# A change to a kernel

A Trainium2 kernel in raw Bass. Each change is traced through the code before it is run; then its result is given, and at the end why.

## The inputs

From the reference program:

~~~python
kernel_name = 'mk_hybrid_d1_jaxref_r8_59cd37'
~~~

The reference program's inputs, by name, type and shape:

~~~text
L0_attn_a_resid: float32 [16, 256, 128]
L0_attn_a_norm_w: float32 [128]
L0_attn_a_skip_w: float32 [256, 128]
L0_attn_a_in_w: float32 [256, 128]
L0_attn_a_conv_w: float32 [256, 1, 4]
L0_attn_a_conv_b: float32 [256]
L0_attn_a_wd1: float32 [64, 256]
L0_attn_a_wd2: float32 [256, 64]
L0_attn_a_wd2_b: float32 [256]
L0_attn_a_wb: float32 [16, 256]
L0_attn_a_wc: float32 [16, 256]
L0_attn_a_A_log: float32 [256, 16]
L0_attn_a_W_D: float32 [256]
L0_attn_a_out_w: float32 [128, 256]
L0_attn_b_W: float32 [400, 128]
L0_ffn_wqkv: float32 [2, 128, 1536]
L0_ffn_q_scale: float32 [2, 64]
L0_ffn_k_scale: float32 [2, 64]
L0_ffn_wo: float32 [2, 512, 128]
L0_ffn_ln_g: float32 [2, 128]
L0_ffn_ln_b: float32 [2, 128]
L0_ffn_w1: float32 [2, 128, 682]
L0_ffn_b1: float32 [2, 682]
L0_ffn_w2: float32 [2, 341, 128]
L0_ffn_b2: float32 [2, 128]
~~~

## The kernel

This version passes the check below. Parts that the changes do not touch are left out, as marked.

~~~python
from contextlib import ExitStack
import concourse.bass as bass
from concourse import mybir
P = 128
F32 = mybir.dt.float32
BF16 = mybir.dt.bfloat16
ALU = mybir.AluOpType
ACT = mybir.ActivationFunctionType
AX = mybir.AxisListType
NSEQ, L, D = 16, 256, 128
T = L // P
E, NS, DD, CONV = 256, 16, 64, 4
EC = E // P
GN = 2
NG = NS // GN
H, DH, W = 8, 64, 64
INNER = H * DH
HID = int(D * 4 * 2 / 3)
HC = (HID + P - 1) // P
HR = [min(P, HID - c * P) for c in range(HC)]
PH, PS = 16, 8
PG = PH // 4
LN_EPS = 1e-5
AHEAD = 2
LN_PARTS = 2
LN_PART = NSEQ // LN_PARTS
CALLS = 2
class Stream:
    def __init__(self, sem, steps):
        self.sem, self.steps = sem, steps
        self.index = {s: n for n, s in enumerate(steps)}
        assert len(self.index) == len(steps)
        self.at = 0
        self.credit = AHEAD * len(steps)
    def __call__(self, i, step):
        return (i + (AHEAD - 1)) * len(self.steps) + (self.index[step] + 1)
    def all(self, i):
        return (i + AHEAD) * len(self.steps)
    def done(self, step):
        assert self.steps[self.at % len(self.steps)] == step, (self.steps[self.at % len(self.steps)], step)
        self.at += 1
        return self.sem, 1
class Stages:
    def __init__(self, new_sem, name, order, stages):
        self.order = order.split()
        self.stage = {s: n for n, st in enumerate(stages) for s in st.split()}
        self.streams = [Stream(new_sem(f"{name}_{n}"), mine) if mine else None for n, mine in
                        enumerate([[s for s in self.order if self.stage[s] == n] for n in range(len(stages))])]
    def at(self, i, step):
        stream = self.streams[self.stage[step]]
        return stream.sem, stream(i, step)
    def done(self, step):
        return self.streams[self.stage[step]].done(step)
def run_windows(eng, stages, step, count):
    n = 1 + max(stages.stage.values())
    def window(k, parity, live):
        for s in stages.order:
            lag = stages.stage[s]
            if lag in live:
                step(s, k - lag, (parity - lag) % 2)
    odd = (count - n + 1) % 2
    for k in range(1, n + odd):
        window(k, k % 2, range(min(k, n)))
    with eng.Fori(0, (count - n + 1) // 2) as p:
        for b in range(2):
            window(2 * p + (n + odd + b), (n + odd + b) % 2, range(n))
    for k in range(count + 1, count + n):
        window(k, k % 2, range(k - count, n))
F_STAGES = [
# ... lines 70 to 74 left out
F_ORDER = {
# ... lines 76 to 80 left out
    "pool": "rn0 vv rv qb0 rn1 qb1 zb"}
P_STAGES = [
    "zc xT xTe g abs min exp ln lg cum hg hi r1 mid mid2 lo hgT he v vc q0 qc0 q1 qc1 k0 kc0 k1 kc1",
    "bc00 e00 s00 ab00 u00 m00 rm00 p00 pT00 pe00 o00 bc01 e01 s01 ab01 u01 m01 rm01 p01 pT01 pe01 o01 "
    "bc02 e02 s02 ab02 u02 m02 rm02 p02 pT02 pe02 o02 bc03 e03 s03 ab03 u03 m03 rm03 p03 pT03 pe03 o03 "
    "bc10 e10 s10 ab10 u10 m10 rm10 p10 pT10 pe10 o10 bc11 e11 s11 ab11 u11 m11 rm11 p11 pT11 pe11 o11 "
    "bc12 e12 s12 ab12 u12 m12 rm12 p12 pT12 pe12 o12 bc13 e13 s13 ab13 u13 m13 rm13 p13 pT13 pe13 o13 rn "
    "y x"]
P_ORDER = {
    "dve": "zc u00 m00 rm00 u01 m01 u02 m02 rm01 pe00 min u03 rm02 pe01 m03 lg cum rm03 hg hi u10 pe02 m10 he "
        "rm10 u11 vc r1 pe03 m11 rm11 u12 m12 pe10 u13 rm12 pe11 m13 mid mid2 rm13 pe12 kc0 pe13 lo kc1 rn y",
    "pe": "bc00 s00 xT bc01 s01 bc02 g s02 bc03 s03 bc10 pT00 s10 o00 pT01 s11 o01 pT02 hgT bc11 s12 pT03 v "
        "bc12 s13 o02 o03 pT10 bc13 q0 pT11 o10 q1 pT12 o11 k0 pT13 o12 k1 o13",
    "act": "e00 ab00 e01 xTe ab01 e02 p00 ab02 abs e03 ab03 p01 exp ln ab10 p02 e10 ab11 p03 e11 ab12 e12 p10 "
        "ab13 p11 e13 qc0 p12 qc1 p13",
    "pool": "x"}
M_STAGES = [
    "sq me rr xr xT xTe xe pad skip gate cv0 cv1 cv2 cv3 xs u bc ue hi r1 mid mid2 lo z abs exp ln pos "
    "delta xx dx",
    "bc0 a0 c0 bx0 h0 hc0 y0 bc1 a1 c1 bx1 h1 hc1 y1 bc2 a2 c2 bx2 h2 hc2 y2 bc3 a3 c3 bx3 h3 hc3 y3 bc4 "
    "a4 c4 bx4 h4 hc4 y4 bc5 a5 c5 bx5 h5 hc5 y5 bc6 a6 c6 bx6 h6 hc6 y6 bc7 a7 c7 bx7 h7 hc7 y7 ys yg "
    "out x"]
M_ORDER = {
# ... lines 104 to 108 left out
def run_layers(eng, stages, step, count):
    n = 1 + max(stages.stage.values())
    assert n == 3 and count % 2 == 0
    def window(k, parity, live, layer_of):
        for s in stages.order:
            lag = stages.stage[s]
            if lag in live:
                layer = layer_of(lag)
                step(s, layer, k - lag - layer * count, (parity - lag) % 2)
    for k in (1, 2):
        window(k, k % 2, range(k), lambda lag: 0)
    for layer in range(2):
        with eng.Fori(0, (count - 2) // 2) as p:
            for b in (1, 0):
                window(2 * p + (layer * count + 4 - b), b, range(n), lambda lag: layer)
        if layer == 0:
            for k in (count + 1, count + 2):
                window(k, k % 2, range(n), lambda lag: int(k - lag > count))
    for k in (2 * count + 1, 2 * count + 2):
        window(k, k % 2, range(k - 2 * count, n), lambda lag: 1)
def build(nc, ins, out):
    with ExitStack() as ctx:
        def sb(name, shape, dt=F32):
            return ctx.enter_context(nc.sbuf_tensor(name, shape, dt))
        m_ctx = ExitStack()
        def m_sb(name, shape, dt=F32):
            return m_ctx.enter_context(nc.sbuf_tensor(name, shape, dt))
        def sem(name):
            return ctx.enter_context(nc.semaphore(name))
        bank = [ctx.enter_context(nc.psum_tensor(f"bank{n}", [P, 512], F32)) for n in range(2)]
        pair = [ctx.enter_context(nc.psum_tensor(f"pair{n}", [P, 1024], F32)) for n in range(3)]
        X = sb("X", [P, NSEQ, L])
        Z = sb("Z", [P, NSEQ, L])
        ident = sb("ident", [P, P])
# ... lines 143 to 159 left out
        const_set = sem("const_set")
# ... lines 161 to 189 left out
        f_last_loaded = sem("f_last_loaded")
        f_table = sem("f_table")
        zeroed = sem("zeroed")
        x_done = sem("x_done")
        pw = dict(wqk=sb("p_wqk", [P, 2, PG, P]), wv=sb("p_wv", [P, D]), wg=sb("p_wg", [P, PH]))
        consts += [(t[:], "p_" + n) for n, t in pw.items()]
        p_v = sb("p_v", [P, 2, T, PH, PS + 1])
        p_g3 = sb("p_g3", [96, 2, L], BF16)
        m_sq = m_sb("m_sq", [P, T, P])
        m_ss = m_sb("m_ss", [P, T])
        m_rr = m_sb("m_rr", [P, T])
        m_xr = m_sb("m_xr", [P, T, P])
        m_xT = m_sb("m_xT", [P, L])
# ... lines 203 to 250 left out
        p_qT = sb("p_qT", [P, 2, PH, L])
        p_kT = sb("p_kT", [P, 2, PG, L])
# ... lines 253 to 257 left out
        p_a = sb("p_a", [P, 2, 4, L])
        p_s = sb("p_s", [P, 2, 4, L])
        p_m = sb("p_m", [P, 2, 4])
        p_rm = sb("p_rm", [P, 2, 4])
        p_p = sb("p_p", [P, 2, 4, L])
        p_pT = sb("p_pT", [P, 2, 8, P])
        p_rn = sb("p_rn", [P, T, PH])
        p_y = sb("p_y", [P, T, PH, PS])
        pe_p, act_p, dve_p, pool_p = (Stages(sem, "p_" + e, P_ORDER[e], P_STAGES) for e in ("pe", "act", "dve", "pool"))
        def credit(eng, *streams):
            for s in streams:
                for t in s.streams if isinstance(s, Stages) else [s]:
                    if t:
                        eng.sem_inc(t.sem, t.credit)
        def half(t, k):
            return t[:, 512 * k:512 * k + 512]
# ... lines 274 to 279 left out
        def m_bcast(g, k):
            return half(pair[1 + g % 2], k).rearrange("p (n l) -> p n l", n=GN)
        def seq(t, i):
            return t[:, i - 1, :]
        def tiles(ap):
            return ap.rearrange("p (t d) -> p t d", t=T)
        def m_before(stages, i, step, g, back):
            return stages.at(i if g >= back else i - 1, f"{step}{(g - back) % NG}")
        M_LAST = NG - 1
        def m_pe(pe, s, i, b):
            k, g = s.rstrip("0123456789"), int("0" + s[len(s.rstrip("0123456789")):])
            if s == "xT":
                pe.wait_ge(*dve_m.at(i, "xr"))
                pe.wait_ge(*dve_m.at(i - 1, "lo"))
                for t in range(T):
                    mm = nc.tensor.transpose(m_xT_ps[:, t * P:t * P + P], m_xr[:, t, :], ident[:])
            elif s == "xe" or s == "skip":
                pe.wait_ge(*act_m.at(i, "xTe"))
                pe.wait_ge(*(dve_m.at(i - 1, "pos") if s == "xe" else act_m.at(i - 1, "gate")))
                o, w = (m_xe_ps, mw["in_w"]) if s == "xe" else (m_sk_ps, mw["skip_w"])
                for c in range(EC):
# ... lines 301 to 311 left out
            elif k == "bc":
                pe.wait_ge(*dve_m.at(i, "lo"))
                pe.wait_ge(*m_before(dve_m, i, "bx", g, 2))
                pe.wait_ge(*m_before(act_m, i, "c", g, 2))
# ... lines 316 to 333 left out
        def m_act(act, s, i, b, z_at):
            k, g = s.rstrip("0123456789"), int("0" + s[len(s.rstrip("0123456789")):])
            if s == "sq":
                act.wait_ge(*pool_m.at(i - 1, "rr"))
                for t in range(T):
                    op = nc.scalar.activation(m_sq[:, t, :], tiles(seq(Z, z_at))[:, t, :], ACT.Square,
                                              accum_out=m_ss[:, t:t + 1])
            elif s == "xTe":
                act.wait_ge(*pe_m.at(i, "xT"))
                op = nc.scalar.activation(m_xT[:], m_xT_ps, ACT.Copy, scale=mw["norm_w"][:])
            elif s == "pad":
                act.wait_ge(*pe_m.at(i, "xe"))
                act.wait_ge(*dve_m.at(i - 1, "cv3"))
                op = nc.scalar.activation(m_pad[:, :, CONV - 1:], m_xe_ps, ACT.Copy)
            elif s == "gate":
                act.wait_ge(*pe_m.at(i, "skip"))
                act.wait_ge(*dve_m.at(i - 2, "yg"))
                op = nc.scalar.activation(m_gate[:, b], m_sk_ps, ACT.Silu)
            elif s == "xs":
                act.wait_ge(*dve_m.at(i, "cv3"))
                act.wait_ge(*dve_m.at(i - 2, "ys"))
                op = nc.scalar.activation(m_xs[:, b], m_xc[:, 1], ACT.Silu)
            elif s == "abs":
                act.wait_ge(*pe_m.at(i, "z"))
                for c in range(EC):
                    op = nc.scalar.activation(m_t[:, 0, c, :], m_xe_ps[:, c, :], ACT.Abs, bias=mw["wd2_b"][:, c:c + 1])
            elif s == "exp":
                act.wait_ge(*act_m.at(i, "abs"))
                op = nc.scalar.activation(m_t[:, 1], m_t[:, 0], ACT.Exp, scale=-1.0)
            elif s == "ln":
                act.wait_ge(*act_m.at(i, "exp"))
                act.wait_ge(*dve_m.at(i - 1, "delta"))
                op = nc.scalar.activation(m_t[:, 2], m_t[:, 1], ACT.Ln, bias=ones[:, 0:1])
            elif k == "a":
                act.wait_ge(const_set, 13)
                act.wait_ge(*dve_m.at(i, "delta"))
                act.wait_ge(*m_before(dve_m, i, "h", g, 2))
                for n in range(GN):
                    for c in range(EC):
                        op = nc.scalar.activation(m_a[:, g % 2, n, c, 1:L], m_delta[:, b, c, 1:L], ACT.Exp,
                                                  scale=m_A[:, c, g * GN + n:g * GN + n + 1])
            elif k == "c":
                act.wait_ge(*pe_m.at(i, f"bc{g}"))
                act.wait_ge(*m_before(pool_m, i, "hc", g, 2))
                op = nc.scalar.activation(m_c[:, g % 2], m_bcast(g, 1), ACT.Copy)
            op.then_inc(*act_m.done(s))
        def m_dve(dve, s, i, b, z_at):
            k, g = s.rstrip("0123456789"), int("0" + s[len(s.rstrip("0123456789")):])
            if s == "xr":
                dve.wait_ge(*pool_m.at(i, "rr"))
                dve.wait_ge(*pe_m.at(i - 1, "xT"))
                for t in range(T):
                    op = nc.vector.tensor_scalar(m_xr[:, t, :], tiles(seq(Z, z_at))[:, t, :], m_rr[:, t:t + 1],
# ... lines 387 to 408 left out
            elif s == "r1":
                dve.wait_ge(*dve_m.at(i, "hi"))
                op = nc.vector.tensor_tensor(m_r[:, 0], m_bc_ps, m_bc[0:32, b], ALU.subtract)
            elif s == "mid":
                dve.wait_ge(*dve_m.at(i, "r1"))
                op = nc.vector.tensor_copy(m_mid[:], m_r[:, 0])
            elif s == "mid2":
                dve.wait_ge(*dve_m.at(i, "r1"))
                op = nc.vector.tensor_copy(m_bc[32:64, b], m_r[:, 0])
            elif s == "lo":
                dve.wait_ge(*dve_m.at(i, "mid"))
                op = nc.vector.tensor_tensor(m_bc[64:96, b], m_r[:, 0], m_mid[:], ALU.subtract)
            elif s == "pos":
                dve.wait_ge(*act_m.at(i, "abs"))
                for c in range(EC):
                    op = nc.vector.tensor_scalar(m_pos[:, c, :], m_xe_ps[:, c, :], mw["wd2_b"][:, c:c + 1], 0.0,
                                                 ALU.add, ALU.max)
            elif s == "delta":
                dve.wait_ge(*dve_m.at(i, "pos"))
                dve.wait_ge(*act_m.at(i, "ln"))
                dve.wait_ge(*act_m.at(i - 2, f"a{M_LAST}"))
                op = nc.vector.tensor_tensor(m_delta[:, b], m_pos[:], m_t[:, 2], ALU.add)
# ... lines 431 to 457 left out
        def m_pool(pool, s, i, b, z_at):
            k, g = s.rstrip("0123456789"), int("0" + s[len(s.rstrip("0123456789")):])
            if s == "me":
                pool.wait_ge(*act_m.at(i, "sq"))
                pool.wait_ge(*dve_m.at(i - 1, "xr"))
                op = nc.gpsimd.tensor_tensor(m_rr[:], m_ss[:], eps_sum[:], ALU.add)
            elif s == "rr":
                pool.wait_ge(*pool_m.at(i, "me"))
                op = nc.gpsimd.tensor_tensor(m_rr[:], m_rr[:], mhalf[:, 0:T], ALU.pow)
            elif s == "xx":
                pool.wait_ge(*dve_m.at(i - 2, "x"))
                op = nc.gpsimd.tensor_tensor(m_xx[:, b], seq(X, z_at), seq(Z, z_at), ALU.add)
            elif s == "dx":
                pool.wait_ge(*dve_m.at(i, "delta"))
                pool.wait_ge(*dve_m.at(i - 2, f"bx{M_LAST}"))
                op = nc.gpsimd.tensor_tensor(m_dx[:, b], m_delta[:, b], m_xs[:, b], ALU.mult)
            elif k == "hc":
                pool.wait_ge(*dve_m.at(i, f"h{g}"))
                pool.wait_ge(*act_m.at(i, f"c{g}"))
                pool.wait_ge(*m_before(pe_m, i, "y", g, 2))
                for n in range(GN):
                    op = nc.gpsimd.tensor_tensor(m_hc[:, g % 2, n], m_h[:, g % 2, n],
                                                 m_c[:, g % 2, n].unsqueeze(1).broadcast_to([P, EC, L]), ALU.mult)
            op.then_inc(*pool_m.done(s))
        def ln_dve(dve, k, ready):
            dve.wait_ge(*ready)
            for i in range(NSEQ):
                for t in range(T):
                    op = nc.vector.bn_stats(lst[:, i, t, :], tiles(X[:, i, :])[:, t, :])
                op.then_inc(ln_stats, 1)
            for half_ in range(LN_PARTS):
                dve.wait_ge(ln_stats, k * NSEQ + (half_ + 1) * LN_PART)
                for i in range(half_ * LN_PART, (half_ + 1) * LN_PART):
                    for t in range(T):
                        op = nc.vector.bn_aggr(lmv[:, i, t, :], lst[:, i, t, :])
                op.then_inc(ln_moments, 1)
            for half_ in range(LN_PARTS):
                q = slice(half_ * LN_PART, (half_ + 1) * LN_PART)
                x, z = (v[:, q, :].rearrange("p i (t d) -> p (i t) d", t=T) for v in (X, Z))
                wide = [P, LN_PART * T, D]
                dve.wait_ge(ln_moments, k * LN_PARTS + half_ + 1)
                nc.vector.tensor_tensor(z, x, lmv[:, q, :, 0].rearrange("p i t -> p (i t)").unsqueeze(2)
                                        .broadcast_to(wide), ALU.subtract).then_inc(ln_centred, 1)
                dve.wait_ge(ln_centred, k * LN_PARTS + half_ + 1)
                dve.wait_ge(ln_rstd, k * LN_PARTS + half_ + 1)
                nc.vector.tensor_tensor(z, z, lrs[:, q, :].rearrange("p i t -> p (i t)").unsqueeze(2)
                                        .broadcast_to(wide), ALU.mult).then_inc(ln_z, LN_PART)
        def ln_pool(pool, k):
            for half_ in range(LN_PARTS):
                q = slice(half_ * LN_PART, (half_ + 1) * LN_PART)
                pool.wait_ge(ln_moments, k * LN_PARTS + half_ + 1)
                nc.gpsimd.tensor_tensor(lve[:, q, :], lmv[:, q, :, 1], eps[:].rearrange("p (i t) -> p i t", t=T),
                                        ALU.add).then_inc(ln_var, 1)
                pool.wait_ge(ln_var, k * LN_PARTS + half_ + 1)
                nc.gpsimd.tensor_tensor(lrs[:, q, :].rearrange("p i t -> p (i t)"),
                                        lve[:, q, :].rearrange("p i t -> p (i t)"),
                                        mhalf[:, 0:LN_PART * T], ALU.pow).then_inc(ln_rstd, 1)
        QK = pair[0][:].rearrange("p (x h d) -> p (x h) d", x=2, h=H)
        SC = pair[1][:].rearrange("p (j k) -> p j k", j=4)
        PT_PS = half(pair[2], 0)
        O_PS = half(pair[2], 1)
        KEYS = [(0, P), (P - W, L)]
        def slot(h):
            return (h % 2) * 2 + (h // 2) % 2
        def part_before(t, g):
            return (f"{t}{g - 1}" if g else f"{t - 1}1", 0) if (t, g) != (0, 0) else ("11", 1)
# ... lines 524 to 627 left out
        def f_act(act, s, i, b):
            k, a = s.rstrip("0123456789"), [int(x) for x in s[len(s.rstrip("0123456789")):]]
            if k == "sq":
                t, = a
                act.wait_ge(*pe_f.at(i, f"qk{t}"))
                act.wait_ge(*(dve_f.at(i, "ss0") if t else dve_f.at(i - 1, "ss1")))
                op = nc.scalar.activation(f_sq[:], pair[0][:], ACT.Square)
            elif k == "ve":
                t, = a
                act.wait_ge(*pe_f.at(i, f"v{t}"))
                act.wait_ge(*pe_f.at(i - 2, "o11"))
                op = nc.scalar.activation(f_v[:, b, t, :, 0:DH], bank[0][:].rearrange("p (h d) -> p h d", h=H), ACT.Copy)
            elif k == "Te":
                t, x = a
                act.wait_ge(*pe_f.at(i, f"T{t}{x}"))
                act.wait_ge(*pe_f.at(i - 2, "s11"))
                T_PS = bank[0][:].rearrange("p (c k) -> p c k", c=4)
                if x:
                    op = nc.scalar.activation(f_kT[:, b, :, t * P:t * P + P], T_PS, ACT.Copy)
                else:
                    for e in range(2):
                        r = slice(DH * e, DH * e + DH)
                        op = nc.scalar.activation(
                            f_qT[r, b].rearrange("p (c e) l -> p c e l", e=2)[:, :, e, t * P:t * P + P], T_PS[r], ACT.Copy)
            elif k == "p":
                t, g = a
                k0, k1 = KEYS[t]
                act.wait_ge(*dve_f.at(i, f"nm{t}{g}"))
                act.wait_ge(*(pe_f.at(i, f"pT{t}0{t}") if g else pe_f.at(i - 1, f"pT{t}1{t}")))
                for j in range(4):
                    op = nc.scalar.activation(f_p[:, t, j, k0:k1], SC[:, j, k0:k1], ACT.Exp, bias=f_nm[:, g, j:j + 1])
            elif k == "pe":
                t, g, y = a
                act.wait_ge(*pe_f.at(i, "pT" + s[2:]))
                act.wait_ge(*(pe_f.at(i, f"o0{g}") if t else pe_f.at(i - 1, f"o1{g}")))
                op = nc.scalar.activation(f_pT[:, g, 4 * y:4 * y + 4, :], PT_PS.rearrange("p (c k) -> p c k", c=4), ACT.Copy)
            elif k == "oe":
                t, = a
                act.wait_ge(*pe_f.at(i, f"oT{t}"))
                act.wait_ge(*pe_f.at(i - 1, "wo"))
                op = nc.scalar.activation(f_oT[:, :, t * P:t * P + P], bank[1][:].rearrange("p (c k) -> p c k", c=4), ACT.Copy)
            elif s == "hb":
                act.wait_ge(*pe_f.at(i, "sh"))
                nc.scalar.activation(f_hb[:, :, 64:128], bank[1][:, 0:128].rearrange("p (t d) -> p t d", t=T), ACT.Copy)
                op = nc.scalar.activation(f_hb[:, :, 0:64], tiles(f_z1[:])[:, :, 0:64], ACT.Copy)
            elif s == "he":
                act.wait_ge(*pe_f.at(i, "hnT"))
                op = nc.scalar.activation(f_hnT[:], bank[1][:, 0:L], ACT.Identity, bias=fw["lb"][:], scale=fw["lg"][:])
            elif s == "g0" or s == "g1":
                act.wait_ge(*pe_f.at(i, "w1a" if s == "g0" else "w1b"))
                for n, c in ((0, 0), (1, 1)) if s == "g0" else ((0, 2),):
                    op = nc.scalar.activation(f_g[0:HR[c], c, :], bank[1][0:HR[c], n * L:n * L + L], ACT.Gelu,
                                              bias=fw["b1"][0:HR[c], 1, c:c + 1])
            op.then_inc(*act_f.done(s))
# ... lines 682 to 694 left out
        def f_dve(dve, s, i, b, z_at, n):
# ... lines 696 to 776 left out
            elif s == "u0" or s == "u1":
                dve.wait_ge(*(act_f.at(i, "g1") if s == "u1" else pe_f.at(i, "w1c")))
                for n, c in ((0, 0), (1, 1)) if s == "u0" else ((1, 2),):
                    r = HR[c]
# ... lines 781 to 788 left out
        def f_pool(pool, s, i, b):
            k, a = s.rstrip("0123456789"), [int(x) for x in s[len(s.rstrip("0123456789")):]]
            if k == "rn":
                t, = a
                pool.wait_ge(*dve_f.at(i, f"cl{t}"))
                pool.wait_ge(*(dve_f.at(i, "kn0") if t else dve_f.at(i - 1, "kn1")))
                op = nc.gpsimd.tensor_tensor(f_rn[:], f_cs[:], mhalf[:], ALU.pow)
            elif k == "qb":
# ... lines 797 to 812 left out
                pool.wait_ge(*dve_f.at(i, "z1"))
                pool.wait_ge(*dve_f.at(i - 1, "z2"))
                op = nc.gpsimd.tensor_tensor(tiles(f_zb[:]), tiles(f_z1[:]),
                                             fw["b2"][:].unsqueeze(1).broadcast_to([P, T, D]), ALU.add)
            op.then_inc(*pool_f.done(s))
        def p_head(g, j):
            return 4 * (2 * (g // 2) + j % 2) + 2 * (g % 2) + j // 2
        def p_before(stages, i, step, t, g, back):
            n = PG * t + g - back
            return stages.at(i if n >= 0 else i - 1, f"{step}{n % (T * PG) // PG}{n % PG}")
        P_LAST = f"{T - 1}{PG - 1}"
        def p_pe(pe, s, i, b):
            k, a = s.rstrip("0123456789"), [int(x) for x in s[len(s.rstrip("0123456789")):]]
            if s == "xT":
                pe.wait_ge(*dve_p.at(i, "zc"))
                pe.wait_ge(*dve_p.at(i - 1, "kc1"))
                for t in range(T):
                    mm = nc.tensor.transpose(bank[0][:, t * P:t * P + P], p_zc[:, t * P:t * P + P], ident[:])
            elif s == "g":
                pe.wait_ge(*act_p.at(i, "xTe"))
                mm = nc.tensor.matmul(bank[0][0:PH, 0:L], pw["wg"][:], p_xT[:], start=True, stop=True)
            elif s == "hgT":
                pe.wait_ge(*dve_p.at(i, "hg"))
                for t in range(T):
                    mm = nc.tensor.matmul(bank[0][:, t * PH:t * PH + PH], p_hg[:, t * P:t * P + P], ident[0:PH, 0:PH],
                                          start=True, stop=True)
            elif s == "v":
                pe.wait_ge(*dve_p.at(i, "he"))
                for t in range(T):
                    mm = nc.tensor.matmul(bank[0][:, t * P:t * P + P], p_xT[:, t * P:t * P + P], pw["wv"][:],
                                          start=True, stop=True)
            elif k == "q" or k == "k":
                y, = a
                pe.wait_ge(*{"q0": dve_p.at(i, "vc"), "q1": act_p.at(i, "qc0"), "k0": act_p.at(i, "qc1"),
                             "k1": dve_p.at(i, "kc0")}[s])
                for g in range(2):
                    mm = nc.tensor.matmul(bank[0][:, g * L:g * L + L], pw["wqk"][:, "qk".index(k), 2 * y + g, :], p_xT[:],
                                          start=True, stop=True)
            elif k == "bc":
                t, g = a
                n = P * (t + 1)
                pe.wait_ge(*dve_p.at(i, "lo"))
                pe.wait_ge(*p_before(act_p, i, "e", t, g, 1))
                for j in range(4):
# ... lines 857 to 860 left out
            elif k == "s":
                t, g = a
                n = P * (t + 1)
                pe.wait_ge(*dve_p.at(i, "kc1"))
                pe.wait_ge(*p_before(act_p, i, "ab", t, g, 1))
                for j in (0, 2, 1, 3):
                    h = p_head(g, j)
                    mm = nc.tensor.matmul(pair[1][:, j * L:j * L + n], p_qT[:, b, h, t * P:t * P + P],
                                          p_kT[:, b, h // 4, 0:n], start=True, stop=True)
            elif k == "pT":
                t, g = a
                pe.wait_ge(*act_p.at(i, f"p{t}{g}"))
                pe.wait_ge(*p_before(dve_p, i, "pe", t, g, 1))
                for j in range(4):
                    for y in range(t + 1):
                        mm = nc.tensor.transpose(pair[2][:, (4 * y + j) * P:(4 * y + j) * P + P],
                                                 p_p[:, g % 2, j, y * P:y * P + P], ident[:])
            elif k == "o":
                t, g = a
                pe.wait_ge(*dve_p.at(i, f"pe{t}{g}"))
                if (t, g) == (0, 0):
                    pe.wait_ge(*dve_p.at(i - 1, "y"))
                for j in range(4):
                    h = p_head(g, j)
                    for y in range(t + 1):
                        mm = nc.tensor.matmul(bank[1][:, (t * PH + h) * (PS + 1):(t * PH + h + 1) * (PS + 1)],
                                              p_pT[:, g % 2, 4 * y + j, :], p_v[:, b, y, h, :], start=y == 0, stop=y == t)
            mm.then_inc(*pe_p.done(s))
        def p_act(act, s, i, b):
            k, a = s.rstrip("0123456789"), [int(x) for x in s[len(s.rstrip("0123456789")):]]
            if s == "xTe":
                act.wait_ge(*pe_p.at(i, "xT"))
                act.wait_ge(*pe_p.at(i - 1, "v"))
                act.wait_ge(*pe_p.at(i - 1, "k1"))
                op = nc.scalar.activation(p_xT[:], bank[0][:, 0:L], ACT.Copy)
            elif s == "abs":
                act.wait_ge(*pe_p.at(i, "g"))
                op = nc.scalar.activation(p_t[:, 0], bank[0][0:PH, 0:L], ACT.Abs)
            elif s == "exp":
                act.wait_ge(*act_p.at(i, "abs"))
                op = nc.scalar.activation(p_t[:, 1], p_t[:, 0], ACT.Exp, scale=-1.0)
            elif s == "ln":
                act.wait_ge(*act_p.at(i, "exp"))
                act.wait_ge(*dve_p.at(i - 1, "lg"))
                op = nc.scalar.activation(p_t[:, 2], p_t[:, 1], ACT.Ln, bias=ones[0:PH, 0:1])
            elif k == "qc":
                y, = a
                act.wait_ge(*pe_p.at(i, f"q{y}"))
                act.wait_ge(*pe_p.at(i - 2, "s" + P_LAST))
                for x in range(4):
                    r = slice(32 * x, 32 * x + 32)
                    op = nc.scalar.activation(p_qT[r, b].rearrange("p (g x) l -> p g x l", x=4)[:, 2 * y:2 * y + 2, x, :],
                                              bank[0][r, :].rearrange("p (g l) -> p g l", g=2), ACT.Copy)
            elif k == "e":
                t, g = a
                n = P * (t + 1)
                act.wait_ge(*pe_p.at(i, f"bc{t}{g}"))
                act.wait_ge(*dve_p.at(i, "he"))
                act.wait_ge(*p_before(dve_p, i, "u", t, g, 2))
                for j in range(4):
                    h = p_head(g, j)
                    op = nc.scalar.activation(p_e[:, g % 2, j, 0:n], pair[0][:, j * L:j * L + n], ACT.Exp, scale=-1.0,
                                              bias=p_hgT[:, b, t, h:h + 1])
            elif k == "ab":
                t, g = a
                n = P * (t + 1)
                act.wait_ge(*pe_p.at(i, f"s{t}{g}"))
                act.wait_ge(*p_before(dve_p, i, "u", t, g, 2))
                op = nc.scalar.activation(p_a[:, g % 2, :, 0:n], pair[1][:].rearrange("p (j l) -> p j l", j=4)[:, :, 0:n],
                                          ACT.Abs)
            elif k == "p":
                t, g = a
                n = P * (t + 1)
                act.wait_ge(*dve_p.at(i, f"rm{t}{g}"))
                act.wait_ge(*p_before(pe_p, i, "pT", t, g, 2))
                for j in range(4):
                    op = nc.scalar.activation(p_p[:, g % 2, j, 0:n], p_s[:, g % 2, j, 0:n], ACT.Square,
                                              scale=p_rm[:, g % 2, j:j + 1])
            op.then_inc(*act_p.done(s))
        def p_dve(dve, s, i, b, z_at):
            k, a = s.rstrip("0123456789"), [int(x) for x in s[len(s.rstrip("0123456789")):]]
            if s == "zc":
                dve.wait_ge(ln_z, 3 * NSEQ)
                dve.wait_ge(*pe_p.at(i - 1, "xT"))
                op = nc.vector.tensor_scalar(p_zc[:], seq(Z, z_at), 1.0, None, ALU.mult)
            elif s == "min":
                dve.wait_ge(*act_p.at(i, "abs"))
                dve.wait_ge(*dve_p.at(i - 1, "hg"))
                op = nc.vector.tensor_scalar(p_t[:, 3], bank[0][0:PH, 0:L], 0.0, None, ALU.min)
            elif s == "lg":
                dve.wait_ge(*act_p.at(i, "ln"))
                dve.wait_ge(*dve_p.at(i, "min"))
                op = nc.vector.tensor_tensor(p_t[:, 4], p_t[:, 3], p_t[:, 2], ALU.subtract)
            elif s == "cum":
                dve.wait_ge(*dve_p.at(i, "lg"))
                op = nc.vector.tensor_tensor_scan(p_t[:, 3], ones[0:PH, :], p_t[:, 4], 0.0, ALU.mult, ALU.add)
            elif s == "hg":
                dve.wait_ge(*dve_p.at(i, "cum"))
                dve.wait_ge(*pe_p.at(i - 1, "hgT"))
                op = nc.vector.tensor_scalar(p_hg[:], p_t[:, 3], 0.5, None, ALU.mult)
            elif s == "hi":
                dve.wait_ge(*dve_p.at(i, "hg"))
                dve.wait_ge(*pe_p.at(i - 2, "bc" + P_LAST))
                op = nc.vector.tensor_copy(p_g3[0:PH, b], p_hg[:])
            elif s == "r1":
                dve.wait_ge(*dve_p.at(i, "hi"))
                op = nc.vector.tensor_tensor(p_t[:, 4], p_hg[:], p_g3[0:PH, b], ALU.subtract)
            elif s == "mid":
                dve.wait_ge(*dve_p.at(i, "r1"))
                op = nc.vector.tensor_copy(p_mid[:], p_t[:, 4])
            elif s == "mid2":
                dve.wait_ge(*dve_p.at(i, "r1"))
                op = nc.vector.tensor_copy(p_g3[32:32 + PH, b], p_t[:, 4])
            elif s == "lo":
                dve.wait_ge(*dve_p.at(i, "mid"))
                op = nc.vector.tensor_tensor(p_g3[64:64 + PH, b], p_t[:, 4], p_mid[:], ALU.subtract)
            elif s == "he":
                dve.wait_ge(*pe_p.at(i, "hgT"))
                dve.wait_ge(*act_p.at(i - 2, "e" + P_LAST))
                op = nc.vector.tensor_copy(p_hgT[:, b], bank[0][:, 0:T * PH].rearrange("p (t h) -> p t h", t=T))
            elif s == "vc":
                dve.wait_ge(*pe_p.at(i, "v"))
                dve.wait_ge(*pe_p.at(i - 2, "o" + P_LAST))
                for t in range(T):
                    op = nc.vector.tensor_copy(p_v[:, b, t, :, 0:PS],
                                               bank[0][:, t * P:t * P + P].rearrange("p (h d) -> p h d", h=PH))
            elif k == "kc":
                y, = a
                dve.wait_ge(*pe_p.at(i, f"k{y}"))
                dve.wait_ge(*pe_p.at(i - 2, "s" + P_LAST))
                op = nc.vector.tensor_copy(p_kT[:, b, 2 * y:2 * y + 2], bank[0][:].rearrange("p (g l) -> p g l", g=2))
            elif k == "u":
# ... lines 993 to 1008 left out
            elif k == "pe":
                t, g = a
                n = 4 * (t + 1)
                dve.wait_ge(*pe_p.at(i, f"pT{t}{g}"))
                dve.wait_ge(*p_before(pe_p, i, "o", t, g, 2))
                op = nc.vector.tensor_copy(p_pT[:, g % 2, 0:n, :], pair[2][:, 0:n * P].rearrange("p (c k) -> p c k", c=n))
            elif s == "rn":
                dve.wait_ge(*pe_p.at(i, "o" + P_LAST))
                op = nc.vector.reciprocal(p_rn[:], bank[1][:, 0:T * PH * (PS + 1)]
                                          .rearrange("p (t h d) -> p t h d", t=T, h=PH)[:, :, :, PS])
            elif s == "y":
                dve.wait_ge(*dve_p.at(i, "rn"))
                dve.wait_ge(*pool_p.at(i - 1, "x"))
                op = nc.vector.tensor_tensor(p_y[:], bank[1][:, 0:T * PH * (PS + 1)]
                                             .rearrange("p (t h d) -> p t h d", t=T, h=PH)[:, :, :, 0:PS],
                                             p_rn[:].unsqueeze(3).broadcast_to([P, T, PH, PS]), ALU.mult)
            op.then_inc(*dve_p.done(s))
        def p_pool(pool, s, i, b, x_at):
            pool.wait_ge(*dve_p.at(i, "y"))
            nc.gpsimd.tensor_tensor(seq(X, x_at), seq(X, x_at), p_y[:].rearrange("p t h d -> p (t h d)"),
                                    ALU.add).then_inc(*pool_p.done(s))
        block = ctx.enter_context(nc.Block())
        @block.sync
        def _(sp):
            xv = ins["x"].rearrange("b (t p) d -> p b t d", p=P)
            for b in range(NSEQ):
                sp.dma_start(tiles(X[:, b, :]), xv[:, b]).then_inc(x_loaded, 16)
            for t, name in consts:
                sp.dma_start(t, ins[name]).then_inc(loaded, 16)
            for call in range(CALLS):
                for layer in range(2):
                    before = (call * 2 + layer) * NSEQ
                    sp.wait_ge(*pe_f.at(before, "v1"))
                    sp.wait_ge(*pe_f.at(before, "qk1"))
                    sp.wait_ge(f_table, call * 2 + layer)
                    for name in f_first:
                        sp.dma_start(fw[name][:], ins["f_" + name][layer]).then_inc(f_first_loaded, 16)
                    sp.wait_ge(*dve_f.at(before, "z2"))
                    for name in f_last:
                        sp.dma_start(fw[name][:], ins["f_" + name][layer]).then_inc(f_last_loaded, 16)
            ov = out.rearrange("b (t p) d -> p b t d", p=P)
            for b in range(NSEQ):
                if b % LN_PART == 0:
                    sp.wait_ge(x_done, NSEQ * (CALLS - 1) + b + LN_PART)
                sp.dma_start(ov[:, b], tiles(X[:, b, :])).then_inc(stored, 16)
            sp.wait_ge(stored, 16 * NSEQ)
        NC = len(consts)
        @block.tensor
        def _(pe):
            credit(pe, pe_m, pe_f, pe_p)
            pe.wait_ge(loaded, 16 * NC)
            run_windows(pe, pe_m, lambda s, i, b: m_pe(pe, s, i, b), NSEQ)
            for call in range(CALLS):
                if call:
                    run_windows(pe, pe_p, lambda s, i, b: p_pe(pe, s, i, b), NSEQ)
                run_layers(pe, pe_f, lambda s, layer, at, b: f_pe(pe, s, (2 * call + layer) * NSEQ + at, b,
                                                                  2 * call + layer + 1), NSEQ)
        @block.scalar
        def _(act):
            credit(act, act_m, act_f, act_p)
            act.wait_ge(loaded, 16 * NC)
            act.wait_ge(const_set, 11)
            nc.scalar.activation(m_A[:], mw["A_log"][:], ACT.Exp).then_inc(const_set, 1)
            act.wait_ge(ln_z, NSEQ)
            run_windows(act, act_m, lambda s, i, b: m_act(act, s, i, b, i), NSEQ)
            for call in range(CALLS):
                if call:
                    act.wait_ge(zeroed, 4)
                    run_windows(act, act_p, lambda s, i, b: p_act(act, s, i, b), NSEQ)
                act.wait_ge(zeroed, 6 if call else 2)
                run_layers(act, act_f, lambda s, layer, at, b: f_act(act, s, (2 * call + layer) * NSEQ + at, b), NSEQ)
        @block.vector
        def _(dve):
            credit(dve, dve_m, dve_f, dve_p)
            ln_dve(dve, 0, (x_loaded, 16 * NSEQ))
            dve.wait_ge(loaded, 16 * NC)
            dve.wait_ge(const_set, 12)
            nc.vector.tensor_scalar(m_A[:], m_A[:], -1.0, None, ALU.mult).then_inc(const_set, 1)
            run_windows(dve, dve_m, lambda s, i, b: m_dve(dve, s, i, b, i), NSEQ)
            ln_dve(dve, 1, dve_m.at(NSEQ, "x"))
            for call in range(CALLS):
                if call:
                    run_windows(dve, dve_p, lambda s, i, b: p_dve(dve, s, i, b, i), NSEQ)
                    ln_dve(dve, 3, pool_p.at(NSEQ, "x"))
                dve.wait_ge(ln_z, (2 + 2 * call) * NSEQ)
                run_layers(dve, dve_f, lambda s, layer, at, b: f_dve(dve, s, (2 * call + layer) * NSEQ + at, b, at,
                                                                     2 * call + layer + 1), NSEQ)
                dve.wait_ge(*dve_f.at((call + 1) * 2 * NSEQ, "z2"))
                for half_ in range(LN_PARTS):
                    q = slice(half_ * LN_PART, (half_ + 1) * LN_PART)
                    nc.vector.tensor_tensor(X[:, q, :], X[:, q, :], Z[:, q, :], ALU.add).then_inc(x_done, LN_PART)
                if call == 0:
                    ln_dve(dve, 2, (x_done, NSEQ))
        @block.gpsimd
        def _(pool):
            credit(pool, pool_m, pool_f, pool_p)
            nc.gpsimd.memset(ones[:], 1.0).then_inc(const_set, 1)
            nc.gpsimd.memset(mhalf[:], -0.5).then_inc(const_set, 1)
            nc.gpsimd.memset(m_pad[:, :, 0:CONV - 1], 0.0).then_inc(const_set, 1)
            nc.gpsimd.memset(m_a[:, :, :, :, 0:1], 0.0).then_inc(const_set, 1)
            nc.gpsimd.memset(f_hT[:, 0:1], 0.0).then_inc(const_set, 1)
            nc.gpsimd.memset(f_v[:, :, :, :, DH:DH + 1].rearrange("p b t h d -> p (b t) h d"), 1.0).then_inc(const_set, 1)
            nc.gpsimd.memset(f_p[:], 0.0).then_inc(const_set, 1)
            nc.gpsimd.memset(p_v[:, :, :, :, PS:PS + 1].rearrange("p b t h d -> p (b t) h d"), 1.0).then_inc(const_set, 1)
            nc.gpsimd.memset(p_g3[:], 0.0).then_inc(const_set, 1)
            nc.gpsimd.memset(eps[:], LN_EPS).then_inc(const_set, 1)
            nc.gpsimd.memset(eps_sum[:], LN_EPS * D).then_inc(const_set, 1)
            pool.wait_ge(const_set, 11)
            ln_pool(pool, 0)
            run_windows(pool, pool_m, lambda s, i, b: m_pool(pool, s, i, b, i), NSEQ)
            ln_pool(pool, 1)
            for call in range(CALLS):
                if call:
                    run_windows(pool, pool_p, lambda s, i, b: p_pool(pool, s, i, b, i), NSEQ)
                    ln_pool(pool, 3)
                pool.wait_ge(*(pool_p.at(NSEQ, "x") if call else dve_m.at(NSEQ, "x")))
                for b in range(2):
                    nc.gpsimd.memset(f_qT[:, b], 0.0).then_inc(zeroed, 1)
                run_layers(pool, pool_f, lambda s, layer, at, b: f_pool(pool, s, (2 * call + layer) * NSEQ + at, b), NSEQ)
                if call == 0:
                    pool.wait_ge(*dve_f.at(2 * NSEQ, "z2"))
                    for b in range(2):
                        nc.gpsimd.memset(p_qT[:, b], 0.0).then_inc(zeroed, 1)
                    ln_pool(pool, 2)
def shape_constants(np, bf16):
# ... lines 1134 to 1160 left out
def lay_out(np, a):
    def chunks(w):
        return w.reshape(-1, P, w.shape[-1]).transpose(1, 0, 2)
    def col(v):
        return v.reshape(-1, P).T
# ... lines 1166 to 1177 left out
    out["m_A_log"] = chunks(a[m + "A_log"])
    out["m_W_D"] = col(a[m + "W_D"])
    w = a["L0_attn_b_W"]
    qk = np.zeros((P, 2, PG, P), w.dtype)
    for x in range(2):
        for h in range(PH):
            qk[:, x, h // 4, 32 * (h % 4):32 * (h % 4) + PS] = w[x * D + h * PS:x * D + (h + 1) * PS].T
    out["p_wqk"] = qk
    out["p_wv"] = w[2 * D:3 * D].T
    out["p_wg"] = w[3 * D:].T
    out["f_wqkv"] = a[f + "wqkv"]
    out["f_wo"] = np.stack([chunks(x) for x in a[f + "wo"]])
    out["f_w1"] = a[f + "w1"]
# ... lines 1191 to 1201 left out
def kernel(**inputs):
# ... lines 1203 to 1210 left out
    for name, v in arrays.items():
        v = np.ascontiguousarray(v)
        feeds[f"in_{name}"] = v
        ins[name] = nc.dram_tensor(f"in_{name}", v.shape, mb.dt.from_np(v.dtype), kind="ExternalInput").ap()
    out = nc.dram_tensor("out_x", (NSEQ, L, D), F32, kind="ExternalOutput").ap()
# ... lines 1216 to 1219 left out
~~~

## The check

Each version is built for the chip and then run in the instruction-level simulator with its race detector on. The run must end, and the outputs must be finite and agree with the reference within bounds. A version can fail by a data race, a semaphore race, a deadlock, NaN or inf, wrong values, a read of memory that it has not written, or a refusal by the build. The simulator fills memory that was never written with NaN and refuses most reads of bytes that still belong to an earlier tile. The race detector takes semaphore waits and drains, with what follows from them, as order. Queue order serves between TensorE's matmuls and transposes, except in the row-tile case below; on another engine it does not order a compute instruction's write after an earlier compute instruction's read, whatever the distance. It also counts as data races, when nothing orders them, two engines on one PSUM bank and 32-partition quadrant, reads included; two matmuls from different row tiles of one tiling mode into one bank and quadrant; and two Pool instructions in which different Q7 cores both read or both write the same 16 partitions, the cores being counted from each operand's start partition. A wait on an engine's compute instruction covers its earlier compute instructions. Most reads of SBUF or PSUM bytes last written under another tensor's name are refused, padding included.

## Change 1, to the kernel above

~~~diff
--- before.py
+++ after.py
@@ -84,12 +84,14 @@
     "bc00 e00 s00 ab00 u00 m00 rm00 p00 pT00 pe00 o00 bc01 e01 s01 ab01 u01 m01 rm01 p01 pT01 pe01 o01 "
     "bc02 e02 s02 ab02 u02 m02 rm02 p02 pT02 pe02 o02 bc03 e03 s03 ab03 u03 m03 rm03 p03 pT03 pe03 o03 "
     "bc10 e10 s10 ab10 u10 m10 rm10 p10 pT10 pe10 o10 bc11 e11 s11 ab11 u11 m11 rm11 p11 pT11 pe11 o11 "
-    "bc12 e12 s12 ab12 u12 m12 rm12 p12 pT12 pe12 o12 bc13 e13 s13 ab13 u13 m13 rm13 p13 pT13 pe13 o13 rn "
-    "y x"]
+    "bc12 e12 s12 ab12 u12 m12 rm12 p12 pT12 pe12 o12 bc13 e13 s13 ab13 u13 m13 rm13 p13 pT13 pe13 o13 "
+    "ot0",
+    "ot1 OT0 rn0 y0 OT1 rn1 y1 x"]
 P_ORDER = {
-    "dve": "zc u00 m00 rm00 u01 m01 u02 m02 rm01 pe00 min u03 rm02 pe01 m03 lg cum rm03 hg hi u10 pe02 m10 he "
-        "rm10 u11 vc r1 pe03 m11 rm11 u12 m12 pe10 u13 rm12 pe11 m13 mid mid2 rm13 pe12 kc0 pe13 lo kc1 rn y",
-    "pe": "bc00 s00 xT bc01 s01 bc02 g s02 bc03 s03 bc10 pT00 s10 o00 pT01 s11 o01 pT02 hgT bc11 s12 pT03 v "
+    "dve": "ot1 zc u00 m00 rn0 rm00 y0 u01 m01 rn1 u02 y1 m02 rm01 pe00 min u03 rm02 pe01 m03 lg cum rm03 hg hi "
+        "u10 pe02 m10 he rm10 u11 vc r1 pe03 m11 rm11 u12 m12 ot0 pe10 u13 rm12 pe11 m13 mid mid2 rm13 pe12 kc0 pe13 "
+        "lo kc1",
+    "pe": "bc00 s00 OT0 bc01 s01 OT1 bc02 s02 xT bc03 g s03 bc10 pT00 s10 o00 pT01 s11 o01 pT02 hgT bc11 s12 pT03 v "
         "bc12 s13 o02 o03 pT10 bc13 q0 pT11 o10 q1 pT12 o11 k0 pT13 o12 k1 o13",
     "act": "e00 ab00 e01 xTe ab01 e02 p00 ab02 abs e03 ab03 p01 exp ln ab10 p02 e10 ab11 p03 e11 ab12 e12 p10 "
         "ab13 p11 e13 qc0 p12 qc1 p13",
@@ -193,7 +195,7 @@
         x_done = sem("x_done")
         pw = dict(wqk=sb("p_wqk", [P, 2, PG, P]), wv=sb("p_wv", [P, D]), wg=sb("p_wg", [P, PH]))
         consts += [(t[:], "p_" + n) for n, t in pw.items()]
-        p_v = sb("p_v", [P, 2, T, PH, PS + 1])
+        p_v = sb("p_v", [P, 2, T, PH, 32])
         p_g3 = sb("p_g3", [96, 2, L], BF16)
         m_sq = m_sb("m_sq", [P, T, P])
         m_ss = m_sb("m_ss", [P, T])
@@ -261,6 +263,7 @@
         p_rm = sb("p_rm", [P, 2, 4])
         p_p = sb("p_p", [P, 2, 4, L])
         p_pT = sb("p_pT", [P, 2, 8, P])
+        p_oT = sb("p_oT", [P, T, PG, P])
         p_rn = sb("p_rn", [P, T, PH])
         p_y = sb("p_y", [P, T, PH, PS])
         pe_p, act_p, dve_p, pool_p = (Stages(sem, "p_" + e, P_ORDER[e], P_STAGES) for e in ("pe", "act", "dve", "pool"))
@@ -365,7 +368,7 @@
                 act.wait_ge(*dve_m.at(i - 1, "delta"))
                 op = nc.scalar.activation(m_t[:, 2], m_t[:, 1], ACT.Ln, bias=ones[:, 0:1])
             elif k == "a":
-                act.wait_ge(const_set, 13)
+                act.wait_ge(const_set, 14)
                 act.wait_ge(*dve_m.at(i, "delta"))
                 act.wait_ge(*m_before(dve_m, i, "h", g, 2))
                 for n in range(GN):
@@ -816,7 +819,11 @@
                                              fw["b2"][:].unsqueeze(1).broadcast_to([P, T, D]), ALU.add)
             op.then_inc(*pool_f.done(s))
         def p_head(g, j):
-            return 4 * (2 * (g // 2) + j % 2) + 2 * (g % 2) + j // 2
+            return 4 * g + j
+        def p_place(g, j):
+            return 2 * (g // 2) + j % 2, 2 * (g % 2) + j // 2
+        OT_PS = bank[1][:].rearrange("p (g q) -> p g q", g=PG)
+        O_HEADS = bank[0][:].rearrange("p (h d) -> p h d", h=PH)
         def p_before(stages, i, step, t, g, back):
             n = PG * t + g - back
             return stages.at(i if n >= 0 else i - 1, f"{step}{n % (T * PG) // PG}{n % PG}")
@@ -826,6 +833,7 @@
             if s == "xT":
                 pe.wait_ge(*dve_p.at(i, "zc"))
                 pe.wait_ge(*dve_p.at(i - 1, "kc1"))
+                pe.wait_ge(*dve_p.at(i - 2, "y1"))
                 for t in range(T):
                     mm = nc.tensor.transpose(bank[0][:, t * P:t * P + P], p_zc[:, t * P:t * P + P], ident[:])
             elif s == "g":
@@ -864,9 +872,9 @@
                 pe.wait_ge(*dve_p.at(i, "kc1"))
                 pe.wait_ge(*p_before(act_p, i, "ab", t, g, 1))
                 for j in (0, 2, 1, 3):
-                    h = p_head(g, j)
-                    mm = nc.tensor.matmul(pair[1][:, j * L:j * L + n], p_qT[:, b, h, t * P:t * P + P],
-                                          p_kT[:, b, h // 4, 0:n], start=True, stop=True)
+                    c, x = p_place(g, j)
+                    mm = nc.tensor.matmul(pair[1][:, j * L:j * L + n], p_qT[:, b, 4 * c + x, t * P:t * P + P],
+                                          p_kT[:, b, c, 0:n], start=True, stop=True)
             elif k == "pT":
                 t, g = a
                 pe.wait_ge(*act_p.at(i, f"p{t}{g}"))
@@ -878,13 +886,18 @@
             elif k == "o":
                 t, g = a
                 pe.wait_ge(*dve_p.at(i, f"pe{t}{g}"))
-                if (t, g) == (0, 0):
-                    pe.wait_ge(*dve_p.at(i - 1, "y"))
-                for j in range(4):
-                    h = p_head(g, j)
-                    for y in range(t + 1):
-                        mm = nc.tensor.matmul(bank[1][:, (t * PH + h) * (PS + 1):(t * PH + h + 1) * (PS + 1)],
-                                              p_pT[:, g % 2, 4 * y + j, :], p_v[:, b, y, h, :], start=y == 0, stop=y == t)
+                if g == 0:
+                    pe.wait_ge(*(dve_p.at(i, "ot0") if t else dve_p.at(i - 1, "ot1")))
+                for y in range(t + 1):
+                    for j in range(4):
+                        mm = nc.tensor.matmul(OT_PS[32 * j:32 * j + 32, g, :], p_v[:, b, y, p_head(g, j), :],
+                                              p_pT[:, g % 2, 4 * y + j, :], start=y == 0, stop=y == t)
+            elif k == "OT":
+                t, = a
+                pe.wait_ge(*dve_p.at(i, "ot1"))
+                pe.wait_ge(*(dve_p.at(i, "y0") if t else dve_p.at(i, "ot0")))
+                for g in range(PG):
+                    mm = nc.tensor.transpose(bank[0][:, g * P:g * P + P], p_oT[:, t, g, :], ident[:])
             mm.then_inc(*pe_p.done(s))
         def p_act(act, s, i, b):
             k, a = s.rstrip("0123456789"), [int(x) for x in s[len(s.rstrip("0123456789")):]]
@@ -1012,19 +1025,24 @@
                 dve.wait_ge(*pe_p.at(i, f"pT{t}{g}"))
                 dve.wait_ge(*p_before(pe_p, i, "o", t, g, 2))
                 op = nc.vector.tensor_copy(p_pT[:, g % 2, 0:n, :], pair[2][:, 0:n * P].rearrange("p (c k) -> p c k", c=n))
-            elif s == "rn":
-                dve.wait_ge(*pe_p.at(i, "o" + P_LAST))
-                op = nc.vector.reciprocal(p_rn[:], bank[1][:, 0:T * PH * (PS + 1)]
-                                          .rearrange("p (t h d) -> p t h d", t=T, h=PH)[:, :, :, PS])
-            elif s == "y":
-                dve.wait_ge(*dve_p.at(i, "rn"))
+            elif k == "ot":
+                t, = a
+                dve.wait_ge(*pe_p.at(i, f"o{t}{PG - 1}"))
+                dve.wait_ge(*pe_p.at(i - 1, f"OT{t}"))
+                op = nc.vector.tensor_copy(p_oT[:, t], OT_PS)
+            elif k == "rn":
+                t, = a
+                dve.wait_ge(*pe_p.at(i, f"OT{t}"))
+                op = nc.vector.reciprocal(p_rn[:, t], O_HEADS[:, :, PS])
+            elif k == "y":
+                t, = a
+                dve.wait_ge(*dve_p.at(i, f"rn{t}"))
                 dve.wait_ge(*pool_p.at(i - 1, "x"))
-                op = nc.vector.tensor_tensor(p_y[:], bank[1][:, 0:T * PH * (PS + 1)]
-                                             .rearrange("p (t h d) -> p t h d", t=T, h=PH)[:, :, :, 0:PS],
-                                             p_rn[:].unsqueeze(3).broadcast_to([P, T, PH, PS]), ALU.mult)
+                op = nc.vector.tensor_tensor(p_y[:, t], O_HEADS[:, :, 0:PS],
+                                             p_rn[:, t].unsqueeze(2).broadcast_to([P, PH, PS]), ALU.mult)
             op.then_inc(*dve_p.done(s))
         def p_pool(pool, s, i, b, x_at):
-            pool.wait_ge(*dve_p.at(i, "y"))
+            pool.wait_ge(*dve_p.at(i, "y1"))
             nc.gpsimd.tensor_tensor(seq(X, x_at), seq(X, x_at), p_y[:].rearrange("p t h d -> p (t h d)"),
                                     ALU.add).then_inc(*pool_p.done(s))
         block = ctx.enter_context(nc.Block())
@@ -1067,13 +1085,14 @@
         def _(act):
             credit(act, act_m, act_f, act_p)
             act.wait_ge(loaded, 16 * NC)
-            act.wait_ge(const_set, 11)
+            act.wait_ge(const_set, 12)
             nc.scalar.activation(m_A[:], mw["A_log"][:], ACT.Exp).then_inc(const_set, 1)
             act.wait_ge(ln_z, NSEQ)
             run_windows(act, act_m, lambda s, i, b: m_act(act, s, i, b, i), NSEQ)
             for call in range(CALLS):
                 if call:
                     act.wait_ge(zeroed, 4)
+                    nc.scalar.preload_act_table_set("natural_log_exp_and_others")
                     run_windows(act, act_p, lambda s, i, b: p_act(act, s, i, b), NSEQ)
                 act.wait_ge(zeroed, 6 if call else 2)
                 run_layers(act, act_f, lambda s, layer, at, b: f_act(act, s, (2 * call + layer) * NSEQ + at, b), NSEQ)
@@ -1082,7 +1101,7 @@
             credit(dve, dve_m, dve_f, dve_p)
             ln_dve(dve, 0, (x_loaded, 16 * NSEQ))
             dve.wait_ge(loaded, 16 * NC)
-            dve.wait_ge(const_set, 12)
+            dve.wait_ge(const_set, 13)
             nc.vector.tensor_scalar(m_A[:], m_A[:], -1.0, None, ALU.mult).then_inc(const_set, 1)
             run_windows(dve, dve_m, lambda s, i, b: m_dve(dve, s, i, b, i), NSEQ)
             ln_dve(dve, 1, dve_m.at(NSEQ, "x"))
@@ -1109,11 +1128,12 @@
             nc.gpsimd.memset(f_hT[:, 0:1], 0.0).then_inc(const_set, 1)
             nc.gpsimd.memset(f_v[:, :, :, :, DH:DH + 1].rearrange("p b t h d -> p (b t) h d"), 1.0).then_inc(const_set, 1)
             nc.gpsimd.memset(f_p[:], 0.0).then_inc(const_set, 1)
-            nc.gpsimd.memset(p_v[:, :, :, :, PS:PS + 1].rearrange("p b t h d -> p (b t) h d"), 1.0).then_inc(const_set, 1)
+            nc.gpsimd.memset(p_v[:, :, :, :, 0:PS + 1].rearrange("p b t h d -> p (b t) h d"), 1.0).then_inc(const_set, 1)
+            nc.gpsimd.memset(p_v[:, :, :, :, PS + 1:].rearrange("p b t h d -> p (b t) h d"), 0.0).then_inc(const_set, 1)
             nc.gpsimd.memset(p_g3[:], 0.0).then_inc(const_set, 1)
             nc.gpsimd.memset(eps[:], LN_EPS).then_inc(const_set, 1)
             nc.gpsimd.memset(eps_sum[:], LN_EPS * D).then_inc(const_set, 1)
-            pool.wait_ge(const_set, 11)
+            pool.wait_ge(const_set, 12)
             ln_pool(pool, 0)
             run_windows(pool, pool_m, lambda s, i, b: m_pool(pool, s, i, b, i), NSEQ)
             ln_pool(pool, 1)
@@ -1181,7 +1201,8 @@
     qk = np.zeros((P, 2, PG, P), w.dtype)
     for x in range(2):
         for h in range(PH):
-            qk[:, x, h // 4, 32 * (h % 4):32 * (h % 4) + PS] = w[x * D + h * PS:x * D + (h + 1) * PS].T
+            c, r = 2 * (h // 8) + h % 2, 2 * (h // 4 % 2) + h // 2 % 2
+            qk[:, x, c, 32 * r:32 * r + PS] = w[x * D + h * PS:x * D + (h + 1) * PS].T
     out["p_wqk"] = qk
     out["p_wv"] = w[2 * D:3 * D].T
     out["p_wg"] = w[3 * D:].T
~~~

### Trace

1. The diff, hunk by hunk.
   - `P_STAGES`: goes from two stages to three. `rn y` leave stage 1, `ot0` ends stage 1, and stage 2 holds `ot1 OT0 rn0 y0 OT1 rn1 y1 x`.
   - `P_ORDER`: "dve" and "pe" are rewritten. "act" and "pool" stay as they were. On PE, `xT` moves from just after `s00` to just after `s02`.
   - Buffers: `p_v` has last dim 9 -> 32, and there is a new `p_oT` [P, 2, 4, 128] fp32.
   - `const_set` thresholds: 13 -> 14, 11 -> 12, 12 -> 13, 11 -> 12.
   - `p_head`, `p_place`, `OT_PS` (bank[1]), `O_HEADS` (bank[0]): head order and views.
   - PE `xT`: gains a wait on `y1` of i - 2.
   - PE `s`: indexes through `p_place`.
   - PE `o`: writes transposed heads into bank[1]. A new `OT` transposes `p_oT` into bank[0].
   - DVE `ot`, `rn`, `y`: one step per t. The pool step waits for `y1`.
   - Scalar: `preload_act_table_set`. Pool: two memsets of `p_v` in place of one.
   - Host: the layout of `qk` is permuted.

2. `const_set` counts. Pool memsets that increment it: ones, mhalf, m_pad, m_a, f_hT, f_v, f_p, p_v, p_v, p_g3, eps, eps_sum, which is 12. Scalar and pool wait for 12. The `m_A` Exp makes 13, which DVE waits for. The DVE multiply makes 14, which `a` waits for. The chain is consistent.

3. Window arithmetic with n = 3, count = 16. odd = (16 - 3 + 1) % 2 = 0. The prologue runs k = 1 (lag 0) and k = 2 (lags 0, 1). The Fori makes 7 trips, k = 2p + 3 + b, so 3 to 16. The epilogue runs k = 17 (lags 1, 2) and k = 18 (lag 2). Each lag sees items 1 to 16, and the buffer parity of an item is i % 2. `Stages` gives None for pool stages 0 and 1 and act stage 2, and `credit` skips None.

4. Head layout. For h = 4g + j, the host puts c = 2(h // 8) + h % 2 and r = 2(h // 4 % 2) + h // 2 % 2. With g = h // 4 and j = h % 4 this is c = 2(g // 2) + j % 2, r = 2(g % 2) + j // 2, which equals `p_place(g, j)`. Example h = 6: g = 1, j = 2, giving c = 0, r = 3 on both sides. `p_qT[:, b, 4 * c + x]` matches the `qc` eviction, where row block x fills slot (g, x).

5. `o` into bank[1]. The output `OT_PS[32 * j:32 * j + 32, g, :]` has 32 partitions at start 0, 32, 64 or 96 and 128 columns. Is an accumulation broken by another start? With t = 1 the order is y = 0 for j = 0..3, then y = 1 for j = 0..3. Each j owns a quadrant, and the Trainium skill's PSUM page makes zero regions per bank and quadrant, so the starts of the other j do not clear it. A later g starts after the earlier g's y = 1. The sums hold. `p_v` columns 9 to 31 are zeroed by the second memset, column 8 keeps the ones of the first and columns 0 to 7 are rewritten by `vc`, so all 32 weights are written bytes.

6. Bank[0] sharing. `OT0` of item k - 2 follows `s00` of item k - 1, whose `pe.wait_ge(*dve_p.at(i, "kc1"))` covers the last stage 0 read of bank[0]. `OT1` waits for `y0`, which waits for `rn0`. `xT` waits for `dve_p.at(i - 2, "y1")`, so the reads of the transposed output are finished before the overwrite. For k = 1 that wait is at i = -1, value index + 1, inside the credit. Storage is protected, but the last wait ties PE to a DVE step of the same window, so the queue order has to be walked.

7. `p_y` and `p_oT`. `y0` waits for pool `x` of the earlier item. `ot1` waits for `OT1` of i - 1, which lies in the earlier window. `OT0` waits for both `ot1` and `ot0` of its item. None of these reaches forward.

8. Queue walk of window k = 2, the first with stages 0 and 1 both live (item 2 in stage 0, item 1 in stage 1).
   - Act stage 1 has e, ab and p for eight places: 24 steps, credit 48. PE stage 0 has xT g hgT v q0 q1 k0 k1: 8 steps, credit 16, and item 1 brings its semaphore to 24.
   - PE, new order without stage 2: `bc00 s00 bc01 s01 bc02 s02 xT bc03 g s03`.
   - Act, unchanged order: `e00 ab00 e01 xTe ab01 e02 p00 ab02`.
   - `bc00`, `s00` of item 1 run on completed item 1 values; act then does `e00`, `ab00` (semaphore 50). `bc01` waits for `e00`, `s01` for `ab00`; both run. Act does `e01` (51).
   - Act reaches `xTe` of item 2: `act.wait_ge(*pe_p.at(i, "xT"))` = (2 + 1) * 8 + 1 = 25. The semaphore holds 24.
   - PE does `bc02`, which needs `e01` (value 51, met). PE reaches `s02`: `pe.wait_ge(*p_before(act_p, i, "ab", t, g, 1))` with t = 0, g = 2 gives n = 1, step `ab01`, index 3, value (1 + 1) * 24 + 4 = 52. The semaphore holds 51.

9. Can anything release either wait? The missing increment of the act stage 1 semaphore is `ab01`, which stands behind `xTe` in act's program. The missing increment of the PE stage 0 semaphore is `xT`, which stands behind `s02` in PE's program. A waiting instruction holds the later ones in its engine's stream, and each semaphore is incremented only by its own stream. So `s02` -> `ab01` -> behind `xTe` -> `xT` -> behind `s02` is a closed cycle. In the earlier order `xT` came right after `s00`, so act was past `xTe` before `s02` needed `ab01`.

10. Is the phase reached? Call 1 runs `run_windows(pe, pe_p, ...)` after the M phase and call 0. The printed M and F orders are untouched apart from the const counts of step 2. Window k = 1 has stage 0 alone, so `xT` and `xTe` meet there without `s02`. Window 2 is therefore the first and certain stop, independent of timing.

11. A second tie from k = 3: `xT` waits for `y1` of item k - 2, and DVE's order puts `y1` after `u02`. The waits of `u` are in the left-out part of p_dve, so this is not needed for the verdict.

12. Remaining places. `p_v` grows by 2 * 2 * 16 * 23 * 4 = 5888 bytes per partition and `p_oT` takes 4096; the full SBUF total cannot be formed from the printed lines. The Trainium skill does not say how a preload call is built. The copies and reciprocal read fp32 PSUM on VectorE, which is legal.

13. Weighing. Numbers, heads, bank protection and counts close. The cycle between TensorE and ScalarE in window 2 of the P phase is built from printed lines only and holds on every schedule. A space or builder refusal would come earlier but nothing printed supports one. The forecast is that the run stops with PE waiting at `s02` and ScalarE at `xTe`.

Verdict before the run: it deadlocks (chance of passing: 3 in 100).

### Result

The version deadlocked.

~~~text
DeadlockException: Deadlock detected!
simulate(): machine quiescent with 21 timeline(s) still parked — deadlock:
  Core 0: ACT waits for PE, PE waits for ACT.
  The program has branches, so an instruction said to be still to come may never run.
  Core 0: ACT is stuck at I-7504 (EventSemaphore, just before kernel.py:908): p_pe_0 (Sem134) is 24 and must be >= 25. PE I-2715 (Matmult, kernel.py:838) would add 1, but comes 6 instructions after I-2707, where PE is stuck; 23 more instructions would add to it.
  Core 0: PE is stuck at I-2707 (Matmult, kernel.py:876): p_act_1 (Sem138) is 51 and must be >= 52. ACT I-7508 (Activation, kernel.py:942) would add 1, but comes 3 instructions after I-7504, where ACT is stuck; 92 more instructions would add to it.
  Core 0: PL is stuck at I-15585 (FusedRegOps, just before kernel.py:1046): p_dve_2 (Sem141) is 10 and must be >= 15. DVE I-11839 (TensorCopy, kernel.py:1032) would add 1, but comes 79 instructions after I-11695, where DVE is stuck; 19 more instructions would add to it.
  Core 0: DVE is stuck at I-11695 (EventSemaphore, just before kernel.py:1011): p_act_1 (Sem138) is 51 and must be >= 52. ACT I-7508 (Activation, kernel.py:942) would add 1, bu
~~~

## Trying a fix

Steps 8 and 9 found it: ACT's 24 against 25 on p_pe_0 is `xTe` waiting for `xT`; PE's 51 against 52 on p_act_1 is `s02` waiting for `ab01`. ACT needs `xTe` after `ab02`, because step 11's `y1` stands behind `u02`.

~~~diff
--- before.py
+++ after.py
@@ -94,5 +94,5 @@
     "pe": "bc00 s00 OT0 bc01 s01 OT1 bc02 s02 xT bc03 g s03 bc10 pT00 s10 o00 pT01 s11 o01 pT02 hgT bc11 s12 pT03 v "
         "bc12 s13 o02 o03 pT10 bc13 q0 pT11 o10 q1 pT12 o11 k0 pT13 o12 k1 o13",
-    "act": "e00 ab00 e01 xTe ab01 e02 p00 ab02 abs e03 ab03 p01 exp ln ab10 p02 e10 ab11 p03 e11 ab12 e12 p10 "
+    "act": "e00 ab00 e01 ab01 e02 p00 ab02 xTe abs e03 ab03 p01 exp ln ab10 p02 e10 ab11 p03 e11 ab12 e12 p10 "
         "ab13 p11 e13 qc0 p12 qc1 p13",
     "pool": "x"}
~~~

ACT can finish `ab01` for `s02` and `ab02` for `u02` before it waits for `xT`, so `y1` can release `xT` from window 3 on. Each ACT stage keeps its internal order, so no count changes; `g` still waits for `xTe`. A walk through the remaining steps closes no further cycle. The left-out waits of `u`, `m` and `rm`, and races or wrong values hidden by the deadlock, remain the risk. Chance of passing: 88 in 100.

The patched version passed the check.

The patched version passed; it was not run on a chip. That bears out the order of both waits with ACT's `xTe` after `ab02`, and cures the deadlock without touching a wait or a count. "ACT needs `xTe` after `ab02`" rests on the left-out waits of `u`, a likely reading that no run tested alone. The patch gives up the early place of `xTe`, before `ab01`, `e02`, `p00` and `ab02`.

## Why change 1 failed

The rule is that the program orders of the engines, two or more, taken together with their waits, must not close a cycle; an engine that waits holds back all its later steps. Before the change `xT` stood ahead of `s02`, so the early `xTe` held nothing that `xT` needed.

A second cycle, from window 3 on, is inferred only: `u02` likely waits for `ab02`, which stood behind `xTe`. The message points the same way: DVE, in the left-out lines, waits for 52 on p_act_1, which is `ab01`.

By the code's waits, a chip would hang too. The Trainium skill's page on debugging hangs lists an unsatisfiable set of semaphore waits as a cause.

The trace in hindsight. The forecast before the failing run was right. Steps 8 and 9 decided it, and their counts hold. The result bears out step 10, and answers step 12's open question about space and the builder: the build went through and the simulation stopped in window 2. Step 11 left a second tie open because the `u` lines are left out; the patched version has `ab02` ahead of `xTe`, so that tie does not close there. The bank and `p_v` reasoning of steps 5 and 6 was not tested by the failing run; the patched version, which keeps those lines, passed the check.

To carry over. When a software-pipelined kernel moves a step later in one engine's order, check every other engine's order for the step that waits on it, and whether anything queued behind that waiter is needed, directly or through other engines, by the moved step or by a step now placed ahead of it.
